# DLRM tower: embedding lookup, bilinear field-pair interactions and a three-layer MLP

A Trainium2 kernel in raw Bass, and a series of changes to it. Each change is traced through the code, then its result is given.

Sixteen fields with small tables are looked up on PE by one-hot matmuls against tables split into three bf16 parts, and the other fields by GpSimd gathers followed by PE transposes; ScalarE moves each block of four fields to `xt`. For each group PE multiplies by the pair matrices into `ps_t`, VectorE multiplies by `xt` into the ring `prod`, and PE sums the products with `ones` into `ps_z`, which ScalarE copies chunk by chunk to `zt`. Layer 1 of the MLP, except for the last chunk, runs early, chunk by chunk, through the bank `ps_x`, and its partial sums are kept in `h1_part`. `late_w` first holds `tbl_rest` and later the weights of MLP layers 1 and 2. PE, VectorE and ScalarE follow the one list `STEPS`, and explicit semaphores order all accesses between engines.

## The inputs

The reference program's inputs, by name, type and shape:

~~~text
dense_ctx: float32 [512, 16]
ids: int32 [512, 40]
tbl_0: float32 [1250, 32]
tbl_1: float32 [1250, 32]
tbl_2: float32 [12500, 32]
tbl_3: float32 [12500, 32]
tbl_4: float32 [1250, 32]
tbl_5: float32 [1000, 32]
tbl_6: float32 [12500, 32]
tbl_7: float32 [125000, 32]
tbl_8: float32 [1250, 32]
tbl_9: float32 [125000, 32]
tbl_10: float32 [1000, 32]
tbl_11: float32 [1000, 32]
tbl_12: float32 [1000, 32]
tbl_13: float32 [1000, 32]
tbl_14: float32 [12500, 32]
tbl_15: float32 [1000, 32]
tbl_16: float32 [125000, 32]
tbl_17: float32 [12500, 32]
tbl_18: float32 [12500, 32]
tbl_19: float32 [1000, 32]
tbl_20: float32 [125000, 32]
tbl_21: float32 [1250, 32]
tbl_22: float32 [125000, 32]
tbl_23: float32 [1000, 32]
tbl_24: float32 [1250, 32]
tbl_25: float32 [12500, 32]
tbl_26: float32 [1000, 32]
tbl_27: float32 [1250, 32]
tbl_28: float32 [125000, 32]
tbl_29: float32 [12500, 32]
tbl_30: float32 [12500, 32]
tbl_31: float32 [1250, 32]
tbl_32: float32 [1000, 32]
tbl_33: float32 [1250, 32]
tbl_34: float32 [1250, 32]
tbl_35: float32 [12500, 32]
tbl_36: float32 [1000, 32]
tbl_37: float32 [1250, 32]
tbl_38: float32 [12500, 32]
tbl_39: float32 [1000, 32]
W_top1: float32 [796, 512]
b_top1: float32 [512]
W_top2: float32 [512, 256]
b_top2: float32 [256]
W_top3: float32 [256, 1]
L0_rec_bilinear_matrices: float32 [780, 32, 32]
~~~

## The kernel

This version passes the check below.

~~~python
from contextlib import ExitStack
import numpy as np
import concourse.bass as bass
from concourse import mybir
F32 = mybir.dt.float32
I32 = mybir.dt.int32
F16 = mybir.dt.float16
BF16 = mybir.dt.bfloat16
ALU = mybir.AluOpType
ACT = mybir.ActivationFunctionType
P = 128
D = 32
FB = P // D
B = 512
BT = B // P
F = 40
NK = F // FB
F_PAIRS = F * (F - 1) // 2
DENSE = 16
N1, N2 = 512, 256
Y_TILES = FB
YB = B // Y_TILES
M1, M2 = N1 // P, N2 // P
ROWS = [1250, 1250, 12500, 12500, 1250, 1000, 12500, 125000, 1250, 125000, 1000, 1000, 1000, 1000, 12500, 1000, 125000,
        12500, 12500, 1000, 125000, 1250, 125000, 1000, 1250, 12500, 1000, 1250, 125000, 12500, 12500, 1250, 1000, 1250,
        1250, 12500, 1000, 1250, 12500, 1000]
OH_BLOCKS = (0, 1, 2, 3)
OH_ROWS = (1000, 1000, 1000, 1250)
OH_P = 125
OH_CHUNKS = [n // OH_P for n in OH_ROWS]
OH_FIRST = [sum(OH_CHUNKS[:j]) for j in range(len(OH_BLOCKS) + 1)]
OH_FIELDS = []
for _n in OH_ROWS:
    OH_FIELDS += [f for f in range(F) if ROWS[f] == _n and f not in OH_FIELDS][:FB]
OTHER_FIELDS = [f for f in range(F) if f not in OH_FIELDS]
SPLIT_AT = {(0, 4): 1, (1, 4): 2, (2, 3): 3}
ON_ACT = [(1, 6), (2, 1), (2, 4), (2, 7), (3, 1), (3, 4), (3, 7)]
ORDER = []
for _k in range(F // FB):
    _from = OH_FIELDS if _k in OH_BLOCKS else OTHER_FIELDS
    _n = len([f for f in ORDER if f in _from])
    ORDER += _from[_n:_n + FB]
assert sorted(ORDER) == list(range(F))
OWN_PAIRS = [[(3, 0), (3, 1), (3, 2)], [(0, 1), (1, 2), (2, 0)]]
OWN_ZERO = [(3, 3), (1, 3)]
assert sorted(tuple(sorted(p)) for p in sum(OWN_PAIRS, [])) == [(a, b) for a in range(FB) for b in range(a + 1, FB)]
def tile_plan():
    tiles = []
    for k in range(NK):
        tiles += [(k, None, k), (k, None, k)]
        tiles += [(k, s, i) for i in range(k) for s in range(FB)]
    return tiles
TILES = tile_plan()
NT = len(TILES)
NG = NT // 2
assert NT % 2 == 0
NBURST = -(-NT // FB)
BPC = D // FB
NC = -(-NBURST // BPC)
SHORT = NBURST - (NC - 1) * BPC
FIRST_SLOT = [k * (k - 1) // 2 + 2 * k for k in range(NK + 1)]
def chunk_of(m):
    return (0, m) if m < SHORT else (1 + (m - SHORT) // BPC, (m - SHORT) % BPC)
def ends_chunk(m):
    return m == NBURST - 1 or chunk_of(m)[0] != chunk_of(m + 1)[0]
def fields_of(t):
    k, s, i = TILES[t]
    if i == k:
        return [(u, ORDER[FB * k + s], ORDER[FB * k + u]) for s, u in OWN_PAIRS[t % 2]]
    return [(u, ORDER[FB * k + s], ORDER[FB * i + u]) for u in range(FB)]
assert (sorted(tuple(sorted(p[1:])) for t in range(NT) for p in fields_of(t))
        == [(a, b) for a in range(F) for b in range(a + 1, F)])
E_RING, PROD_RING, DVE_RING, ACT_RING = 4, 6, 4, 2
XT_AFTER = {3: 5, 4: 5, 5: 7, 6: 9, 7: 11, 8: 13, 9: 15}
HOT_BEFORE = {("transpose", 0): [(0, 8)], ("group", 0): [(1, 2)], ("transpose", 1): [(1, 6)], ("group", 1): [(2, 2)],
              ("group", 2): [(2, 2)], ("transpose", 2): [(2, 4)], ("group", 4): [(3, 3)], ("group", 5): [(3, 3)],
              ("group", 7): [(3, 3)], ("transpose", 3): [(3, 1)]}
EARLY = [((0,), (18, 20, 22, 24)), ((1,), (26, 30, 34, 37)), ((2,), (40, 44, 48, 52)), ((3,), (56, 60, 64, 68)),
         ((4,), (72, 76, 80, 84)), ((5,), (88, 92, 96, 99))]
LATE = [(6, 0), (6, 1), (6, 2), (6, 3)]
W1_SPLIT = 2
W1_LOADS = {6: (0, W1_SPLIT), 7: (W1_SPLIT, NC)}
MLP_AT = 6
MLP_LOADS = 2 * 16
EARLY_MM = [(M1 * e + m, m, c, c == chunks[0], c == chunks[-1])
            for e, (chunks, _) in enumerate(EARLY) for m in range(M1) for c in chunks]
def step_plan():
    units = []
    for k in range(NK):
        g = k * k
        units.append((k, [g]))
        units += [(k, [g + 1 + 2 * i, g + 2 + 2 * i]) for i in range(k)]
    early_at = [at for chunks, ats in EARLY for at in ats for _ in chunks]
    steps = [("transpose", 0), ("group", 0), ("transpose", 1), ("group", 1), ("group", 2), ("group", 3), ("transpose", 2)]
    bursts = 0
    early = 0
    for k, groups in units[3:]:
        steps += [("group", g) for g in groups]
        g = groups[-1]
        while 2 * bursts + 1 <= g - 3:
            steps.append(("burst", bursts))
            bursts += 1
        transpose_next = g >= k * k + XT_AFTER.get(k + 1, NG) - 1 and ("transpose", k + 1) not in steps
        while early < len(early_at) and early_at[early] <= g:
            steps.append(("layer 1", early))
            early += 1
        if transpose_next and k + 1 < NK:
            steps.append(("transpose", k + 1))
    steps += [("burst", m) for m in range(bursts, NBURST)]
    steps += [("layer 1 late", n) for n in range(len(LATE))]
    with_hot = []
    chunks = [0] * len(OH_BLOCKS)
    for step in steps:
        for j, n in HOT_BEFORE.get(step, []):
            with_hot += [("hot", (j, c)) for c in range(chunks[j], chunks[j] + n)]
            chunks[j] += n
        with_hot.append(step)
    for j, k in enumerate(OH_BLOCKS):
        at = with_hot.index(("hot", (j, OH_CHUNKS[j] - 1)))
        assert at < with_hot.index(("transpose", k)) and (k == 0 or at > with_hot.index(("transpose", k - 1)))
    assert [k for what, k in with_hot if what == "transpose"] == list(range(NK))
    assert [j for what, j in with_hot if what == "layer 1"] == list(range(len(EARLY_MM)))
    return with_hot
STEPS = step_plan()
HOTS = [k for what, k in STEPS if what == "hot"]
assert sorted(HOTS) == [(j, c) for j in range(len(OH_BLOCKS)) for c in range(OH_CHUNKS[j])]
DVE_HOTS = [h for h in HOTS if h not in ON_ACT]
ACT_HOTS = [h for h in HOTS if h in ON_ACT]
def is_last_hot(h):
    return h[1] == OH_CHUNKS[h[0]] - 1
def slot_free(hots, n, ring):
    if n < ring:
        return None, 0
    h = hots[n - ring]
    return ("block", OH_BLOCKS[h[0]]) if is_last_hot(h) else ("used", len([i for i in hots[:n - ring + 1]
                                                                             if not is_last_hot(i)]))
def t_pairs():
    begin = next(g for what, g in STEPS[STEPS.index(("transpose", OH_BLOCKS[2])):] if what == "group")
    pair, before, last_in = [], [], {}
    ring = [0, 1]
    for g in range(NG):
        if g == begin:
            ring.append(2)
        pair.append(ring.pop(0))
        ring.append(pair[-1])
        before.append(last_in.get(pair[-1]))
        last_in[pair[-1]] = g
    return pair, before
PAIR, PAIR_BEFORE = t_pairs()
assert sorted(PAIR[-3:]) == [0, 1, 2]
BANK_OF = {OH_BLOCKS[1]: "ps_z", OH_BLOCKS[2]: "ps_t"}
def shared_bank_waits():
    waits = {}
    blocks = units = 0
    user = None
    for step in STEPS:
        what, k = step
        if what == "transpose" and k not in BANK_OF or what == "hot" and OH_BLOCKS[k[0]] not in BANK_OF:
            b = k if what == "transpose" else OH_BLOCKS[k[0]]
            if user != b:
                assert user is None
                waits[step] = (blocks, units)
                user = b
            if what == "transpose":
                blocks, user = b + 1, None
        elif what == "layer 1":
            unit, _, _, first, last = EARLY_MM[k]
            if first:
                assert user is None
                waits[step] = (blocks, units)
            user = None if last else "layer 1"
            units = unit + 1
    return waits
SHARED_BANK_WAITS = shared_bank_waits()
FREE = FB * SHORT
assert NT == FB * NBURST and FREE + DENSE <= D
def z_row(t, target):
    c, v = chunk_of(t // FB)
    return P * c + D * (t % FB) + FB * v + target
def dlrm_tower(nc, ids, ids_oh_rows, small_tables, tables, w_pairs, dense_t, w1, w2, vectors, out):
    ctx = ExitStack()
    with ctx:
        def sb(name, shape, dt=F32):
            return ctx.enter_context(nc.sbuf_tensor(name, shape, dt))
        def sem(name):
            return ctx.enter_context(nc.semaphore(name))
        idx = sb("idx", [P, BT * F], I32)
        emb = sb("emb", [P, E_RING, BT, P])
        tbl_oh = sb("tbl_oh", [P, OH_FIRST[-1] * FB * D])
        ramp = sb("ramp", [P, OH_FIRST[-1]])
        neg_ramp = sb("neg_ramp", [P, OH_FIRST[-1]])
        late_w = sb("late_w", [P, max(NC * N1 + M1 * N2, OH_FIRST[-1] * FB * D)])
        late_z = sb("late_z", [P, (NC + M1) * B])
        tbl_rest = late_w[:, 0:OH_FIRST[-1] * FB * D]
        tbl_last = sb("tbl_last", [P, OH_FIRST[-1] * FB * D], BF16)
        w1_sb = late_w[:, 0:NC * N1].rearrange("p (c n) -> p c n", c=NC)
        w2_sb = late_w[:, NC * N1:NC * N1 + M1 * N2].rearrange("p (c n) -> p c n", c=M1)
        n_small = len(OH_FIELDS)
        ids_raw = sb("ids_raw", [n_small, B], I32)
        ids_few = sb("ids_few", [n_small, B], F16)
        to_all = sb("to_all", [n_small, n_small, P], F16)
        ids_oh = sb("ids16", [P, len(OH_BLOCKS), FB, B], F16)
        zt = late_z[:, 0:NC * B].rearrange("p (c b) -> p c b", c=NC)
        h1_part = late_z[:, NC * B:(NC + M1) * B].rearrange("p (m b) -> p m b", m=M1)
        xt = sb("xt", [P, NK, B])
        hot_dve = sb("hot_dve", [P, DVE_RING, FB, B], BF16)
        hot_act = sb("hot_act", [P, ACT_RING, FB, B], BF16)
        w_sb = sb("w_sb", [P, FIRST_SLOT[NK] * P])
        prod = sb("prod", [P, PROD_RING, 2 * B])
        ones = sb("ones", [P, BPC * D])
        ident = sb("ident", [P, P])
        vec_sb = sb("vec_sb", [P, M2 + M1 + M2])
        w3_sb, b1_sb, b2_sb = vec_sb[:, 0:M2], vec_sb[:, M2:M2 + M1], vec_sb[:, M2 + M1:]
        h1 = prod[:, 0:2, :].rearrange("p r (h b) -> p (r h) b", b=B)
        h2 = prod[:, 2, :].rearrange("p (h b) -> p h b", b=B)
        y_sb = prod[:, 3, 0:YB]
        ps_t = [ctx.enter_context(nc.psum_tensor(f"ps_t{n}", [P, 2 * B], F32)) for n in range(3)]
        ps_z = ctx.enter_context(nc.psum_tensor("ps_z", [P, B], F32))
        ps_x = ctx.enter_context(nc.psum_tensor("ps_x", [P, B], F32))
        ps_block = {k: ps_z[:, :] if bank == "ps_z" else ps_t[2][:, 0:B] for k, bank in BANK_OF.items()}
        ps_late = [ps_t[PAIR[NG - 3 + m // 2]][:, m % 2 * B:(m % 2 + 1) * B] for m in range(M1)]
        ps_h2 = [ps_t[PAIR[NG - 1]][:, m * B:(m + 1) * B] for m in range(M2)]
        ids_in = sem("ids_in")
        gathered = [sem(f"gathered{k}") for k in range(NK)]
        w_in = [sem(f"w_in{k}") for k in range(NK)]
        mlp_in = sem("mlp_in")
        w1_in = {chunks: sem(f"w1_in{chunks[0]}") for chunks in W1_LOADS.values()}
        ident_zero, ident_made = sem("ident_zero"), sem("ident_made")
        ones_zero, ones_made = sem("ones_zero"), sem("ones_made")
        ramp_made = sem("ramp_made")
        neg_ramp_made = sem("neg_ramp_made")
        ids_raw_in, ids_few_made, to_all_made = sem("ids_raw_in"), sem("ids_few_made"), sem("to_all_made")
        ids_spread, ids_oh_made = sem("ids_spread"), sem("ids_oh_made")
        tbl_in = [sem(f"tbl_in{j}") for j in range(len(OH_BLOCKS))]
        tbl_rest_made, tbl_last_made = sem("tbl_rest_made"), sem("tbl_last_made")
        hot_made_dve, hot_made_act = sem("hot_made_dve"), sem("hot_made_act")
        hot_used_dve, hot_used_act = sem("hot_used_dve"), sem("hot_used_act")
        distance_made = sem("distance_made")
        dense_in = sem("dense_in")
        h1_early, h1_kept = sem("h1_early"), sem("h1_kept")
        h1_added = sem("h1_added")
        transposed = sem("transposed")
        moved = sem("moved")
        t_made = sem("t_made")
        multiplied = sem("multiplied")
        summed = sem("summed")
        z_moved = sem("z_moved")
        h1_made, h1_act = sem("h1_made"), sem("h1_act")
        h2_made, h2_act, h2_dve = sem("h2_made"), sem("h2_act"), sem("h2_dve")
        y_made, y_moved, y_out = sem("y_made"), sem("y_moved"), sem("y_out")
        block = ctx.enter_context(nc.Block())
        def wait_slot(engine, hots, n, ring, used):
            what, count = slot_free(hots, n, ring)
            if what == "block":
                engine.wait_ge(transposed, count + 1)
            elif what == "used":
                engine.wait_ge(used, count)
        def upper_halves(words):
            return words.bitcast(BF16).rearrange("p (n half) -> p n half", half=2)[:, :, 1]
        def tbl_cols(j):
            return slice(OH_FIRST[j] * FB * D, OH_FIRST[j + 1] * FB * D)
        def hot_rows(j):
            return slice(OH_FIRST[j], OH_FIRST[j + 1])
        @block.sync
        def _(sp):
            def load_weights(k):
                cols = slice(FIRST_SLOT[k] * P, FIRST_SLOT[k + 1] * P)
                sp.dma_start(w_sb[:, cols], w_pairs[:, cols]).then_inc(w_in[k], 16)
            def load_small_tables(j):
                sp.dma_start(tbl_oh[:, tbl_cols(j)], small_tables[:, tbl_cols(j)]).then_inc(tbl_in[j], 16)
            sp.dma_start(ids_raw[:, :], ids_oh_rows).then_inc(ids_raw_in, 16)
            sp.dma_start(idx[:, :], ids).then_inc(ids_in, 16)
            load_small_tables(0)
            load_small_tables(1)
            load_weights(0)
            load_small_tables(2)
            load_small_tables(3)
            for k in range(1, 4):
                load_weights(k)
            for k in range(4, NK):
                sp.wait_ge(transposed, k - 2)
                load_weights(k)
                if k == MLP_AT:
                    sp.dma_start(w2_sb, w2.rearrange("(c p) n -> p c n", p=P)).then_inc(mlp_in, 16)
                    sp.wait_ge(z_moved, 1)
                    sp.dma_start(zt[FREE:FREE + DENSE, 0, :], dense_t).then_inc(dense_in, 16)
                    sp.dma_start(vec_sb[:, :], vectors).then_inc(mlp_in, 16)
                if k in W1_LOADS:
                    c0, c1 = W1_LOADS[k]
                    sp.dma_start(w1_sb[:, c0:c1, :],
                                 w1[c0 * P:c1 * P, :].rearrange("(c p) n -> p c n", p=P)).then_inc(w1_in[c0, c1], 16)
            sp.wait_ge(y_moved, 1)
            sp.dma_start(out.rearrange("(q b) o -> q (o b)", q=Y_TILES), y_sb[0::D, :]).then_inc(y_out, 16)
            sp.wait_ge(y_out, 16)
        looked_up = [k for k in range(NK) if k not in OH_BLOCKS]
        @block.gpsimd
        def _(pool):
            nc.gpsimd.memset(ident[:, :], 0.0).then_inc(ident_zero, 1)
            pool.wait_ge(ident_zero, 1)
            nc.gpsimd.affine_select(out=ident[:, :], in_=ident[:, :], compare_op=ALU.not_equal, fill=1.0,
                                    base=0, pattern=[[-1, P]], channel_multiplier=1).then_inc(ident_made, 1)
            for j in range(len(OH_BLOCKS)):
                nc.gpsimd.iota(ramp[:, hot_rows(j)], pattern=[[1, OH_CHUNKS[j]]], base=0,
                               channel_multiplier=OH_CHUNKS[j], allow_small_or_imprecise_dtypes=True).then_inc(ramp_made, 1)
            pool.wait_ge(ids_in, 16)
            for n, k in enumerate(looked_up):
                if n >= E_RING:
                    pool.wait_ge(transposed, looked_up[n - E_RING] + 1)
                for u in range(FB):
                    field = ORDER[FB * k + u]
                    for t in range(BT):
                        at = t * F + field
                        nc.gpsimd.indirect_dma_start(
                            emb[:, n % E_RING, t, u * D:(u + 1) * D], None, tables[field],
                            bass.IndirectOffsetOnAxis(ap=idx[:, at:at + 1], axis=0)).then_inc(gathered[k], 16)
        GATHERED = FB * BT * 16
        @block.scalar
        def _(act):
            def one_hot(n):
                j, c = ACT_HOTS[n]
                wait_slot(act, ACT_HOTS, n, ACT_RING, hot_used_act)
                o = hot_act[:, n % ACT_RING, :, :]
                at = OH_FIRST[j] + c
                nc.scalar.activation(o, ids_oh[:, j, :, :], ACT.Abs, bias=neg_ramp[:, at:at + 1]).then_inc(distance_made, 1)
                act.wait_ge(distance_made, n + 1)
                nc.scalar.activation(o, o, ACT.Relu, bias=1.0, scale=-1.0).then_inc(hot_made_act, 1)
            act.wait_ge(ramp_made, len(OH_BLOCKS))
            nc.scalar.activation(neg_ramp[:, :], ramp[:, :], ACT.Copy, scale=-1.0).then_inc(neg_ramp_made, 1)
            for h in range(2 * len(OH_BLOCKS)):
                act.wait_ge(ids_spread, h + 1)
                nc.scalar.activation(ids_oh[:, h // 2, h % 2 * 2:h % 2 * 2 + 2, :].rearrange("p f b -> p (f b)"),
                                     ps_t[h % 3][:, :], ACT.Copy).then_inc(ids_oh_made, 1)
            act.wait_ge(neg_ramp_made, 1)
            act.wait_ge(ids_oh_made, 2 * len(OH_BLOCKS))
            one_hot(0)
            for what, k in STEPS:
                if what == "hot" and k in ACT_HOTS and ACT_HOTS.index(k) + 1 < len(ACT_HOTS):
                    one_hot(ACT_HOTS.index(k) + 1)
                if what == "transpose":
                    act.wait_ge(transposed, k + 1)
                    nc.scalar.activation(xt[:, k, :], ps_block.get(k, ps_x[:, :]), ACT.Copy).then_inc(moved, 1)
                elif what == "burst" and ends_chunk(k):
                    c = chunk_of(k)[0]
                    act.wait_ge(summed, k + 1)
                    nc.scalar.activation(zt[:, c, :], ps_z[:, :], ACT.Copy).then_inc(z_moved, 1)
                elif what == "layer 1" and EARLY_MM[k][0] < M1:
                    unit, m = EARLY_MM[k][:2]
                    act.wait_ge(mlp_in, MLP_LOADS)
                    act.wait_ge(h1_early, unit + 1)
                    nc.scalar.activation(h1_part[:, unit, :], ps_x[:, :], ACT.Identity,
                                         bias=b1_sb[:, unit:unit + 1]).then_inc(h1_kept, 1)
            for m in range(M1):
                act.wait_ge(h1_added, m + 1)
                nc.scalar.activation(h1[:, m, :], h1_part[:, m, :], ACT.Relu).then_inc(h1_act, 1)
            act.wait_ge(h2_made, 1)
            nc.scalar.activation(h2[:, 0, :], ps_h2[0], ACT.Relu, bias=b2_sb[:, 0:1]).then_inc(h2_act, 1)
        @block.vector
        def _(dve):
            def one_hot(n):
                j, c = DVE_HOTS[n]
                if n == 0 or DVE_HOTS[n - 1][0] != j:
                    dve.wait_ge(ids_oh_made, 2 * j + 2)
                wait_slot(dve, DVE_HOTS, n, DVE_RING, hot_used_dve)
                at = OH_FIRST[j] + c
                nc.vector.tensor_scalar(hot_dve[:, n % DVE_RING, :, :], ids_oh[:, j, :, :],
                                        ramp[:, at:at + 1], None, ALU.is_equal).then_inc(hot_made_dve, 1)
            def split_table(j):
                cols = tbl_cols(j)
                dve.wait_ge(tbl_in[j], 16)
                nc.vector.tensor_tensor(tbl_rest[:, cols], tbl_oh[:, cols], upper_halves(tbl_oh[:, cols]),
                                        ALU.subtract).then_inc(tbl_rest_made, 1)
                dve.wait_ge(tbl_rest_made, j + 1)
                nc.vector.tensor_tensor(tbl_last[:, cols], tbl_rest[:, cols], upper_halves(tbl_rest[:, cols]),
                                        ALU.subtract).then_inc(tbl_last_made, 1)
            dve.wait_ge(ident_made, 1)
            nc.vector.tensor_copy(to_all[:, :, :], ident[0:n_small, 0:n_small].rearrange("p (f a) -> p f a", a=1)
                                  .broadcast_to([n_small, n_small, P])).then_inc(to_all_made, 1)
            dve.wait_ge(ids_raw_in, 16)
            nc.vector.tensor_copy(ids_few[:, :], ids_raw[:, :]).then_inc(ids_few_made, 1)
            nc.vector.memset(ones[:, :], 0.0).then_inc(ones_zero, 1)
            dve.wait_ge(ones_zero, 1)
            for g in range(FB):
                nc.vector.memset(ones[g * D:(g + 1) * D, g::D + FB], 1.0).then_inc(ones_made, 1)
            dve.wait_ge(ramp_made, len(OH_BLOCKS))
            split_table(0)
            for n in range(DVE_RING - 1):
                one_hot(n)
            for what, k in STEPS:
                if what == "hot":
                    if k in DVE_HOTS:
                        n = DVE_HOTS.index(k) + DVE_RING - 1
                        if n < len(DVE_HOTS):
                            one_hot(n)
                    if k in SPLIT_AT:
                        split_table(SPLIT_AT[k])
                elif what == "layer 1" and EARLY_MM[k][0] >= M1:
                    unit, m = EARLY_MM[k][:2]
                    dve.wait_ge(h1_kept, unit - M1 + 1)
                    dve.wait_ge(h1_early, unit + 1)
                    nc.vector.tensor_tensor(h1_part[:, m, :], ps_x[:, :], h1_part[:, m, :], ALU.add).then_inc(h1_kept, 1)
                elif what == "group":
                    g = k
                    kb, _, i = TILES[2 * g]
                    if i == kb:
                        dve.wait_ge(moved, kb + 1)
                    dve.wait_ge(t_made, g + 1)
                    if g >= PROD_RING:
                        dve.wait_ge(summed, (g - PROD_RING) // 2 + 1)
                    nc.vector.tensor_tensor(prod[:, g % PROD_RING, :].rearrange("p (i b) -> p i b", i=2),
                                            ps_t[PAIR[g]][:, :].rearrange("p (i b) -> p i b", i=2),
                                            xt[:, i:i + 1, :].broadcast_to([P, 2, B]), ALU.mult).then_inc(multiplied, 1)
            for m in range(M1):
                dve.wait_ge(h1_kept, len(EARLY_MM) - M1 + m + 1)
                dve.wait_ge(h1_made, m + 1)
                nc.vector.tensor_tensor(h1_part[:, m, :], ps_late[m], h1_part[:, m, :],
                                        ALU.add).then_inc(h1_added, 1)
            dve.wait_ge(mlp_in, MLP_LOADS)
            dve.wait_ge(h2_made, 2)
            nc.vector.tensor_scalar(h2[:, 1, :], ps_h2[1], b2_sb[:, 1:2], 0.0,
                                    ALU.add, ALU.max).then_inc(h2_dve, 1)
            dve.wait_ge(y_made, 1)
            nc.vector.tensor_copy(y_sb, ps_z[:, 0:YB]).then_inc(y_moved, 1)
        @block.tensor
        def _(pe):
            pe.wait_ge(to_all_made, 1)
            pe.wait_ge(ids_few_made, 1)
            for h in range(2 * len(OH_BLOCKS)):
                if h >= 3:
                    pe.wait_ge(ids_oh_made, h - 2)
                for f in range(2):
                    last = nc.tensor.matmul(ps_t[h % 3][:, f * B:(f + 1) * B], to_all[:, 2 * h + f, :], ids_few[:, :],
                                            start=True, stop=True)
                last.then_inc(ids_spread, 1)
            for what, k in STEPS:
                if what == "hot":
                    j, c = k
                    if k in ACT_HOTS:
                        n = ACT_HOTS.index(k)
                        hot, made, used = hot_act[0:OH_P, n % ACT_RING, :, :], hot_made_act, hot_used_act
                    else:
                        n = DVE_HOTS.index(k)
                        hot, made, used = hot_dve[0:OH_P, n % DVE_RING, :, :], hot_made_dve, hot_used_dve
                    bank = ps_block.get(OH_BLOCKS[j], ps_x[:, :])
                    if c == 0:
                        pe.wait_ge(tbl_last_made, j + 1)
                        blocks, units = SHARED_BANK_WAITS.get(("hot", k), (0, 0))
                        if blocks:
                            pe.wait_ge(moved, blocks)
                        if OH_BLOCKS[j] == OH_BLOCKS[2]:
                            pe.wait_ge(ids_oh_made, 2 * len(OH_BLOCKS))
                    pe.wait_ge(made, n + 1)
                    cols = slice((OH_FIRST[j] + c) * FB * D, (OH_FIRST[j] + c + 1) * FB * D)
                    parts = [upper_halves(tbl_oh[0:OH_P, cols]), upper_halves(tbl_rest[0:OH_P, cols]), tbl_last[0:OH_P, cols]]
                    for part, values in enumerate(parts):
                        for s in range(FB):
                            last = nc.tensor.matmul(bank[s * D:(s + 1) * D, :], values[:, s * D:(s + 1) * D],
                                                    hot[:, s, :],
                                                    start=(c == 0 and part == 0), stop=(is_last_hot(k) and part == 2))
                    last.then_inc(transposed if is_last_hot(k) else used, 1)
                elif what == "transpose" and k not in OH_BLOCKS:
                    blocks, units = SHARED_BANK_WAITS[what, k]
                    if blocks:
                        pe.wait_ge(moved, blocks)
                    if units:
                        pe.wait_ge(h1_kept, units)
                    pe.wait_ge(gathered[k], GATHERED)
                    for t in range(BT):
                        last = nc.tensor.transpose(ps_x[:, t * P:(t + 1) * P],
                                                   emb[:, looked_up.index(k) % E_RING, t, :], ident[:, :])
                    last.then_inc(transposed, 1)
                elif what == "group":
                    g = k
                    if PAIR_BEFORE[g] is not None:
                        pe.wait_ge(multiplied, PAIR_BEFORE[g] + 1)
                    elif PAIR[g] == 2:
                        pe.wait_ge(moved, OH_BLOCKS[2] + 1)
                    else:
                        pe.wait_ge(ids_oh_made, 2 * len(OH_BLOCKS))
                    kk, _, i = TILES[2 * g]
                    if i == kk:
                        pe.wait_ge(w_in[kk], 16)
                        pe.wait_ge(moved, kk + 1)
                    for half in range(2):
                        o = ps_t[PAIR[g]][:, half * B:(half + 1) * B]
                        if i == kk:
                            at = (FIRST_SLOT[kk] + half) * P
                            for s, u in OWN_PAIRS[half] + [OWN_ZERO[half]]:
                                last = nc.tensor.matmul(o[u * D:(u + 1) * D, :],
                                                        w_sb[s * D:(s + 1) * D, at + u * D:at + (u + 1) * D],
                                                        xt[s * D:(s + 1) * D, kk, :], start=True, stop=True)
                        else:
                            s = TILES[2 * g + half][1]
                            at = (FIRST_SLOT[kk] + 2 + i) * P
                            last = nc.tensor.matmul(o, w_sb[s * D:(s + 1) * D, at:at + P], xt[s * D:(s + 1) * D, kk, :],
                                                    start=True, stop=True)
                    last.then_inc(t_made, 1)
                elif what == "burst":
                    m = k
                    if m == 0:
                        pe.wait_ge(ones_made, FB)
                        pe.wait_ge(moved, OH_BLOCKS[1] + 1)
                    pe.wait_ge(multiplied, min(2 * m + 2, NG))
                    c, v = chunk_of(m)
                    if v == 0 and c >= 1:
                        pe.wait_ge(z_moved, c)
                    for t in range(FB * m, min(FB * (m + 1), NT)):
                        q = t % FB
                        last = nc.tensor.matmul(ps_z[q * D:(q + 1) * D, :], ones[:, v * D:(v + 1) * D],
                                                prod[:, t // 2 % PROD_RING, t % 2 * B:(t % 2 + 1) * B],
                                                start=(v == 0), stop=ends_chunk(m))
                    last.then_inc(summed, 1)
                elif what == "layer 1 late":
                    c, m = LATE[k]
                    pe.wait_ge(multiplied, NG - 2 + m // 2)
                    pe.wait_ge(z_moved, c + 1)
                    last = nc.tensor.matmul(ps_late[m], w1_sb[:, c, m * P:(m + 1) * P], zt[:, c, :],
                                            start=True, stop=True)
                    last.then_inc(h1_made, 1)
                elif what == "layer 1":
                    unit, m, c, first, is_last = EARLY_MM[k]
                    if first:
                        pe.wait_ge(moved, SHARED_BANK_WAITS[what, k][0])
                        pe.wait_ge(w1_in[(0, W1_SPLIT) if c < W1_SPLIT else (W1_SPLIT, NC)], 16)
                        if c == 0:
                            pe.wait_ge(dense_in, 16)
                        if unit >= 1:
                            pe.wait_ge(h1_kept, unit)
                    pe.wait_ge(z_moved, c + 1)
                    last = nc.tensor.matmul(ps_x[:, :], w1_sb[:, c, m * P:(m + 1) * P], zt[:, c, :],
                                            start=first, stop=is_last)
                    if is_last:
                        last.then_inc(h1_early, 1)
            pe.wait_ge(multiplied, NG)
            pe.wait_ge(mlp_in, MLP_LOADS)
            for c in range(M1):
                pe.wait_ge(h1_act, c + 1)
                for m in range(M2):
                    last = nc.tensor.matmul(ps_h2[m], w2_sb[:, c, m * P:(m + 1) * P], h1[:, c, :],
                                            start=(c == 0), stop=(c == M1 - 1))
                    if c == M1 - 1:
                        last.then_inc(h2_made, 1)
            pe.wait_ge(h2_act, 1)
            pe.wait_ge(h2_dve, 1)
            for c in range(M2):
                for q in range(Y_TILES):
                    last = nc.tensor.matmul(ps_z[q * D:q * D + 1, 0:YB], w3_sb[:, c:c + 1], h2[:, c, q * YB:(q + 1) * YB],
                                            start=(c == 0), stop=(c == M2 - 1), tile_position=(0, q * D))
            last.then_inc(y_made, 1)
def pair_index():
    i, j = np.triu_indices(F, k=1)
    at = np.zeros((F, F), np.int64)
    at[i, j] = np.arange(F_PAIRS)
    return at
def laid_out_weights(w):
    at = pair_index()
    o = np.zeros((FB, D, FIRST_SLOT[NK], FB, D), w.dtype)
    for k in range(NK):
        for i in range(k + 1):
            pairs = ([(half, s, u) for half in range(2) for s, u in OWN_PAIRS[half]] if i == k
                     else [(2 + i, s, u) for s in range(FB) for u in range(FB)])
            for slot, s, u in pairs:
                src, tgt = ORDER[FB * k + s], ORDER[FB * i + u]
                o[s, :, FIRST_SLOT[k] + slot, u, :] = w[at[tgt, src]].T if tgt < src else w[at[src, tgt]]
    return o.reshape(P, FIRST_SLOT[NK] * P)
def laid_out_w1(w1):
    at = pair_index()
    o = np.zeros((NC * P, w1.shape[1]), w1.dtype)
    for t in range(NT):
        for u, src, tgt in fields_of(t):
            o[z_row(t, u)] = w1[at[min(src, tgt), max(src, tgt)]]
    o[FREE:FREE + DENSE] = w1[F_PAIRS:]
    return o
def laid_out_small_tables(tables):
    t = np.zeros((P, OH_FIRST[-1], FB, D), tables[0].dtype)
    for j, n in enumerate(OH_CHUNKS):
        rows = np.stack(tables[FB * j:FB * j + FB]).reshape(FB, OH_P, n, D)
        t[0:OH_P, OH_FIRST[j]:OH_FIRST[j + 1]] = rows.transpose(1, 2, 0, 3)
    return t.reshape(P, OH_FIRST[-1] * FB * D)
def kernel(**inputs):
    import concourse.bacc as bacc
    from concourse.bass_utils import run_bass_kernel_spmd
    a = {n: np.asarray(v) for n, v in inputs.items()}
    w_pairs = laid_out_weights(a["L0_rec_bilinear_matrices"])
    arrays = {
        "ids": np.ascontiguousarray(a["ids"].reshape(BT, P, F).transpose(1, 0, 2)).reshape(P, BT * F),
        "ids_oh": np.ascontiguousarray(a["ids"].T[OH_FIELDS]).reshape(len(OH_BLOCKS), FB * B),
        "small_tables": laid_out_small_tables([a[f"tbl_{f}"] for f in OH_FIELDS]),
        "w_pairs": w_pairs,
        "dense_t": np.ascontiguousarray(a["dense_ctx"].T),
        "w1": laid_out_w1(a["W_top1"]),
        "w2": a["W_top2"],
        "vectors": np.concatenate([a["W_top3"].reshape(M2, P).T, a["b_top1"].reshape(M1, P).T,
                                   a["b_top2"].reshape(M2, P).T], axis=1),
    }
    for f in OTHER_FIELDS:
        arrays[f"tbl_{f}"] = a[f"tbl_{f}"]
    nc = bacc.Bacc("TRN2", target_bir_lowering=False, num_devices=1)
    ap = {n: nc.dram_tensor(n, v.shape, mybir.dt.from_np(v.dtype), kind="ExternalInput").ap() for n, v in arrays.items()}
    out = nc.dram_tensor("y", (B, 1), F32, kind="ExternalOutput").ap()
    dlrm_tower(nc, ap["ids"], ap["ids_oh"], ap["small_tables"], {f: ap[f"tbl_{f}"] for f in OTHER_FIELDS},
               ap["w_pairs"],
               ap["dense_t"], ap["w1"], ap["w2"], ap["vectors"], out)
    r = run_bass_kernel_spmd(nc, [arrays], core_ids=[0])
    return r.results[0]["y"]
~~~

## The check

Each version is built for the chip and then run in the instruction-level simulator with its race detector on. The run must end, and the outputs must be finite and agree with the reference within bounds. A version can fail by a data race (a PSUM bank conflict among them), a semaphore race, a deadlock, NaN or inf, wrong values, a read of memory that it has not written, or a refusal by the build. The simulator fills memory that was never written with NaN and refuses most reads of bytes that still belong to an earlier tile.

## Change 1, to the kernel above

~~~diff
--- before.py
+++ after.py
@@ -75,8 +75,7 @@
 HOT_BEFORE = {("transpose", 0): [(0, 8)], ("group", 0): [(1, 2)], ("transpose", 1): [(1, 6)], ("group", 1): [(2, 2)],
               ("group", 2): [(2, 2)], ("transpose", 2): [(2, 4)], ("group", 4): [(3, 3)], ("group", 5): [(3, 3)],
               ("group", 7): [(3, 3)], ("transpose", 3): [(3, 1)]}
-EARLY = [((0,), (18, 20, 22, 24)), ((1,), (26, 30, 34, 37)), ((2,), (40, 44, 48, 52)), ((3,), (56, 60, 64, 68)),
-         ((4,), (72, 76, 80, 84)), ((5,), (88, 92, 96, 99))]
+EARLY = [((0, 1), (26, 30, 34, 40)), ((2, 3), (56, 62, 68, 76)), ((4, 5), (88, 92, 96, 99))]
 LATE = [(6, 0), (6, 1), (6, 2), (6, 3)]
 W1_SPLIT = 2
 W1_LOADS = {6: (0, W1_SPLIT), 7: (W1_SPLIT, NC)}
@@ -201,6 +200,7 @@
         to_all = sb("to_all", [n_small, n_small, P], F16)
         ids_oh = sb("ids16", [P, len(OH_BLOCKS), FB, B], F16)
         zt = late_z[:, 0:NC * B].rearrange("p (c b) -> p c b", c=NC)
+        h1_more = tbl_oh[:, 0:2 * M1 * B].rearrange("p (m b) -> p m b", m=2 * M1)
         h1_part = late_z[:, NC * B:(NC + M1) * B].rearrange("p (m b) -> p m b", m=M1)
         xt = sb("xt", [P, NK, B])
         hot_dve = sb("hot_dve", [P, DVE_RING, FB, B], BF16)
@@ -238,6 +238,7 @@
         distance_made = sem("distance_made")
         dense_in = sem("dense_in")
         h1_early, h1_kept = sem("h1_early"), sem("h1_kept")
+        h1_joined = sem("h1_joined")
         h1_added = sem("h1_added")
         transposed = sem("transposed")
         moved = sem("moved")
@@ -313,6 +314,13 @@
                         nc.gpsimd.indirect_dma_start(
                             emb[:, n % E_RING, t, u * D:(u + 1) * D], None, tables[field],
                             bass.IndirectOffsetOnAxis(ap=idx[:, at:at + 1], axis=0)).then_inc(gathered[k], 16)
+            for n in range((len(EARLY) - 1) * M1):
+                m = n % M1
+                pool.wait_ge(h1_kept, M1 + n + 1)
+                if n >= M1:
+                    pool.wait_ge(h1_joined, n - M1 + 1)
+                nc.gpsimd.tensor_tensor(h1_part[:, m, :], h1_part[:, m, :], h1_more[:, n, :],
+                                        ALU.add).then_inc(h1_joined, 1)
         GATHERED = FB * BT * 16
         @block.scalar
         def _(act):
@@ -343,12 +351,15 @@
                     c = chunk_of(k)[0]
                     act.wait_ge(summed, k + 1)
                     nc.scalar.activation(zt[:, c, :], ps_z[:, :], ACT.Copy).then_inc(z_moved, 1)
-                elif what == "layer 1" and EARLY_MM[k][0] < M1:
+                elif what == "layer 1" and EARLY_MM[k][4]:
                     unit, m = EARLY_MM[k][:2]
                     act.wait_ge(mlp_in, MLP_LOADS)
                     act.wait_ge(h1_early, unit + 1)
-                    nc.scalar.activation(h1_part[:, unit, :], ps_x[:, :], ACT.Identity,
-                                         bias=b1_sb[:, unit:unit + 1]).then_inc(h1_kept, 1)
+                    if unit >= M1:
+                        nc.scalar.activation(h1_more[:, unit - M1, :], ps_x[:, :], ACT.Copy).then_inc(h1_kept, 1)
+                    else:
+                        nc.scalar.activation(h1_part[:, unit, :], ps_x[:, :], ACT.Identity,
+                                             bias=b1_sb[:, unit:unit + 1]).then_inc(h1_kept, 1)
             for m in range(M1):
                 act.wait_ge(h1_added, m + 1)
                 nc.scalar.activation(h1[:, m, :], h1_part[:, m, :], ACT.Relu).then_inc(h1_act, 1)
@@ -393,11 +404,6 @@
                             one_hot(n)
                     if k in SPLIT_AT:
                         split_table(SPLIT_AT[k])
-                elif what == "layer 1" and EARLY_MM[k][0] >= M1:
-                    unit, m = EARLY_MM[k][:2]
-                    dve.wait_ge(h1_kept, unit - M1 + 1)
-                    dve.wait_ge(h1_early, unit + 1)
-                    nc.vector.tensor_tensor(h1_part[:, m, :], ps_x[:, :], h1_part[:, m, :], ALU.add).then_inc(h1_kept, 1)
                 elif what == "group":
                     g = k
                     kb, _, i = TILES[2 * g]
@@ -410,7 +416,7 @@
                                             ps_t[PAIR[g]][:, :].rearrange("p (i b) -> p i b", i=2),
                                             xt[:, i:i + 1, :].broadcast_to([P, 2, B]), ALU.mult).then_inc(multiplied, 1)
             for m in range(M1):
-                dve.wait_ge(h1_kept, len(EARLY_MM) - M1 + m + 1)
+                dve.wait_ge(h1_joined, (len(EARLY) - 2) * M1 + m + 1)
                 dve.wait_ge(h1_made, m + 1)
                 nc.vector.tensor_tensor(h1_part[:, m, :], ps_late[m], h1_part[:, m, :],
                                         ALU.add).then_inc(h1_added, 1)
~~~

The change accumulates the early layer-1 products over pairs of chunks, has ScalarE evacuate every unit, and gives the addition of later partial sums to GpSimd. Two things are to be checked: whether every read of `tbl_oh` is finished before `h1_more` overwrites its bytes, and whether the waits on `h1_kept` and `h1_joined` order every access to `h1_part`.

`h1_more` covers 2·4·512 = 4096 of the 34·4·32 = 4352 columns of `tbl_oh`. VectorE reads them in `split_table`, and PE in the hot matmuls, which wait for `tbl_last_made` at j + 1. Unit 4 makes the first write to `h1_more`, in a step after group 56, while transpose 3 stands after group 8. In that transpose step ScalarE waits for `transposed` >= 4, raised by the last hot matmul. The PSUM page of the Trainium skill says that matmuls complete in program order, so all hot reads, and through `tbl_last_made` VectorE's reads, are over.

`EARLY_MM[k][4]` is true once per unit, so ScalarE raises `h1_kept` 12 times, and units 0 to 3 write `h1_part`. GpSimd addition n waits for `h1_kept` >= 5 + n, which covers those writes and `h1_more[:, n, :]`. From n = 4 it also waits for `h1_joined` >= n - 3, the earlier addition to the same m. VectorE waits for `h1_joined` >= 5 + m, up to all 8, and the final Relu waits for `h1_added`. Every access is ordered and every count is reached.

Verdict: it passes the check.

Result: the version passed the check.

## Change 2, on top of change 1

~~~diff
--- before.py
+++ after.py
@@ -77,7 +77,7 @@
               ("group", 7): [(3, 3)], ("transpose", 3): [(3, 1)]}
 EARLY = [((0, 1), (26, 30, 34, 40)), ((2, 3), (56, 62, 68, 76)), ((4, 5), (88, 92, 96, 99))]
 LATE = [(6, 0), (6, 1), (6, 2), (6, 3)]
-W1_SPLIT = 2
+W1_SPLIT = 3
 W1_LOADS = {6: (0, W1_SPLIT), 7: (W1_SPLIT, NC)}
 MLP_AT = 6
 MLP_LOADS = 2 * 16
~~~

The change moves the boundary between the two loads of `w1_sb`, so that the first load carries three chunks and the second the rest. Two things are to be checked: whether the first load writes over `tbl_rest` only after its last read there, and whether each early layer-1 matmul is ordered after the `w1_in` load that carries its chunk.

The load at k = 6 now fills chunks 0 to 2, columns 0 to 1535 of `late_w`, over `tbl_rest`. SP issues it after `sp.wait_ge(transposed, k - 2)`, a count of 4, which the last hot matmul of block 3 raises. Matmuls complete in program order by the PSUM page of the Trainium skill, and they waited for `tbl_last_made`, so every PE and VectorE read of `tbl_rest` is over. This place holds.

The load at k = 7 fills chunks 3 to 6 and raises its own semaphore. PE waits on `w1_in` only under `if first:`, and picks the load by that matmul's chunk. Units 4 to 7 take chunks (2, 3). Their first matmul has c = 2 < 3 and waits for the first load; their second has c = 3 and waits only on `pe.wait_ge(z_moved, c + 1)`, which ScalarE raises after `summed`. PE's first wait on the second load is at unit 8, where c = 4. So unit 4 reads `w1_sb[:, 3, 0:128]`, columns 1536 to 1663 of `late_w`, with no wait on the DMA that writes them: a data race.

Verdict: it fails with a data race.

Result: the version failed with a data race.

~~~text
RaceCondition: Single-core race (core 0)
READ(late_w) without proper synchronization with prior op WRITE(late_w) that updates w1_in3 to 16, but this READ only waited on w1_in3 >= 0. The prior op is SDMA packets on HWDGE queue of SP (qSPDynamicHW) engines 0,1,2,3,4,5,6,7,8,9,10,11,12,13,14,15 (#18 on engine 0).
Prior Instruction I-75 :  SP DMACopy out=[dt.float32@late_w_set+1536:[[4608, 128], [512, 4], [1, 512]]] in=[dt.float32@w1_set+196608:[[512, 128], [65536, 4], [1, 512]]] queue=qSPDynamicHW mode=Copy oob_is_err=True cce_op=AluOpType.bypass single_packet=False ant_dge_precooked=True  update:S[w1_in3]+=16
[cut]
~~~

## Change 3, on top of change 1

~~~diff
--- before.py
+++ after.py
@@ -351,7 +351,7 @@
                     c = chunk_of(k)[0]
                     act.wait_ge(summed, k + 1)
                     nc.scalar.activation(zt[:, c, :], ps_z[:, :], ACT.Copy).then_inc(z_moved, 1)
-                elif what == "layer 1" and EARLY_MM[k][4]:
+                elif what == "layer 1" and EARLY_MM[k][0] < M1:
                     unit, m = EARLY_MM[k][:2]
                     act.wait_ge(mlp_in, MLP_LOADS)
                     act.wait_ge(h1_early, unit + 1)
~~~

The change alters the condition under which ScalarE handles a "layer 1" step, testing the unit number against `M1` instead of the last-chunk flag. Two things are to be checked: whether each unit's sum in `ps_x` is evacuated exactly once and before PE overwrites it, and whether `h1_kept` reaches every count that PE and GpSimd wait for.

`EARLY_MM` has 24 entries, two per unit, and entries 0 to 7 carry units 0 to 3. The test `EARLY_MM[k][0] < M1` is true for both entries of such a unit, so ScalarE writes `h1_part[:, 0, :]` from `ps_x` twice for unit 0. Before the second write stand `act.wait_ge(mlp_in, MLP_LOADS)` and `act.wait_ge(h1_early, unit + 1)`, a count of 1; the first write already met both, and neither counts its completion. The ScalarE page of the Trainium skill says that back-to-back ACTIVATEs overlap, so the two writes are unordered: a data race.

Writing one sum twice would not itself harm a chip. But the first activation's `h1_kept` = 1 already lets PE start unit 1 in `ps_x`, which the second activation reads.

Units 4 to 11 are not evacuated, so `h1_kept` ends at 8, while PE's unit 9 and GpSimd's addition n = 4 wait for 9. That second fault would stop the kernel after group 92; the double write comes after group 26 and is met first.

Verdict: it fails with a data race.

Result: the version failed with a data race.

~~~text
RaceCondition: Single-core race (core 0)
WRITE(late_z) without proper synchronization with prior op WRITE(late_z) which is Activation instruction #32, but this WRITE is only synchronized with Activation instructions through #31.
Prior Instruction I-471 : ACT Activation wait:S[h1_early]>=1 out=[dt.float32@late_z_set+3584:[[5632, 128], [1, 512]]] in=[dt.float32@ps_x_set:[[512, 128], [1, 512]], dt.float32@vec_sb_set+2:[[8, 128], [1, 1]], 1, 0] func=ActivationFunctionType.Identity  update:S[h1_kept]++1
Current Instruction I-474 : ACT Activation wait:S[h1_early]>=1 out=[dt.float32@late_z_set+3584:[[5632, 128], [1, 512]]] in=[dt.float32@ps_x_set:[[512, 128], [1, 512]], dt.float32@vec_sb_set+2:[[8, 128], [1, 1]], 1, 0] func=ActivationFunctionType.Identity  update:S[h1_kept]++1
Prior Instruction Traceback:
  File
~~~
